# A change to a kernel

A Trainium2 kernel in raw Bass. Each change is traced through the code before it is run; then its result is given, and at the end why.

## The inputs

From the reference program:

~~~python
kernel_name = 'mk_xattn_ffn_d1_seqx_r8_8a40aa'
~~~

The reference program's inputs, by name, type and shape:

~~~text
x: float32 [4, 256, 128]
ctx_768: float32 [4, 256, 96]
L0_xattn_q_w: float32 [128, 128]
L0_xattn_q_b: float32 [128]
L0_xattn_kv_w: float32 [96, 256]
L0_xattn_kv_b: float32 [256]
L0_xattn_proj_w: float32 [128, 128]
L0_xattn_proj_b: float32 [128]
L0_ffn_ln1_w: float32 [128]
L0_ffn_ln2_w: float32 [128]
L0_ffn_Wq: float32 [128, 128]
L0_ffn_bq: float32 [128]
L0_ffn_Wk: float32 [128, 32]
L0_ffn_bk: float32 [32]
L0_ffn_Wv: float32 [128, 32]
L0_ffn_bv: float32 [32]
L0_ffn_qn_w: float32 [8]
L0_ffn_kn_w: float32 [8]
L0_ffn_Wg: float32 [8, 8]
L0_ffn_bg: float32 [8]
L0_ffn_Wo: float32 [128, 128]
L0_ffn_bo: float32 [128]
L0_ffn_Wr: float32 [128, 8]
L0_ffn_br: float32 [8]
L0_ffn_W1: float32 [8, 128, 512]
L0_ffn_b1: float32 [8, 512]
L0_ffn_W2: float32 [8, 256, 128]
L0_ffn_b2: float32 [8, 128]
~~~

## The kernel

This version passes the check below. Parts that the changes do not touch are left out, as marked.

~~~python
import numpy as np
import concourse.bass as bass
from concourse import mybir
from contextlib import ExitStack
B, T, C = 4, 256, 128
CD = 96
H, HD = 16, 8
G = 4
E, HID = 8, 256
P = 128
TT = T // P
NT = B * TT
QKV = C + 2 * G * HD
NPART = 3
ROWS = NPART * NPART * HD
KROWS = 96
MROWS = KROWS + 2
RING = 3
# ... lines 19 to 21 left out
HALF = H // 2
BEATS = H // 4 * TT
SCALE = HD ** -0.5
NEWTON = 3
ET = NT + E - 1
SKIP = 1 << 20
# ... lines 28 to 33 stand in the diff
C_QB, C_KB, C_LN1, C_LN2, C_QN, C_KN, C_BG, C_P, C_VB = 0, 1, 2, 3, 4, 5, 6, 7, 8
NCOL = C_VB + 1
N_I, N_BEF = 0, P
NNUM = N_BEF + E * E
R_PB, R_BQKV, R_BO, R_BR = 0, C, C + QKV, 2 * C + QKV
NROW = R_BR + E
def transformer(nc, x, ctxT, cols, rows, wq, wk, wv, wp, wqkv, wg, wo, wr, w1, w2, ident, tri, rope,
# ... lines 41 to 45 left out
    with ctx:
        NE = 2 * B
        def sb(name, shape, dt=fp32):
            return ctx.enter_context(nc.sbuf_tensor(name, shape, dt))
        def ps(name, cols):
            return ctx.enter_context(nc.psum_tensor(name, [P, cols], fp32))
        def sem(name):
            return ctx.enter_context(nc.semaphore(name))
        X = sb("X", [P, NT, C])
        CT = sb("CT", [CD, B * T])
        COL = sb("COL", [P, NCOL])
        ROW = sb("ROW", [P, NROW])
        WQ, WK, WV = sb("WQ", [C, C]), sb("WK", [CD, C]), sb("WV", [CD, C])
# ... lines 59 to 62 left out
        ID = sb("ID", [P, P])
        IDB = sb("IDB", [P, P], bf16)
        TRI = sb("TRI", [P, P])
# ... lines 66 to 68 left out
        NEGHALF = sb("NEGHALF", [P, 64])
# ... lines 70 to 72 left out
        NUM = sb("NUM", [P, NNUM])
        BEFB = sb("BEFB", [P, P], bf16)
        PARTB = sb("PARTB", [P, P], bf16)
        ONEB = sb("ONEB", [P, P], bf16)
# ... lines 77 to 79 left out
        VBT = sb("VBT", [C, P])
# ... lines 81 to 84 left out
        MV1 = sb("MV1", [P, NT, 2])
        ST = sb("ST", [P, NT, 6])
        SM1 = sb("SM1", [P, NT])
        XN = sb("XN", [P, NT, C])
        XNT = [sb(f"XNT{i}", [C, T]) for i in range(2)]
        QKF = [sb(f"QKF{i}", [P, 2, T]) for i in range(2)]
        R1 = [sb(f"R1{i}", [P, 2, T]) for i in range(2)]
        PT = [sb(f"PT{i}", [P, NPART, 2, T], bf16) for i in range(2)]
        QA = [sb(f"QA{i}", [P, H, T], bf16) for i in range(RING)]
        KA = [sb(f"KA{i}", [P, H, T], bf16) for i in range(RING)]
        VA = [sb(f"VA{i}", [P, TT, H, 32]) for i in range(B)]
        VB = [sb(f"VB{i}", [P, TT, G, 32]) for i in range(B)]
# ... lines 97 to 140 left out
        BASEB = sb("BASEB", [P, E], bf16)
# ... lines 142 to 144 left out
        NROOM = H * T // 2 // HROW
        HOMES = [words(A[e % RING]) for e, A in ((NE - 3, KA), (NE - 3, QA), (NE - 2, KA))]
        WJ = [VA[i][:, :, :, :].rearrange("p k h c -> p (k h c)")[:, 0:W1C] for i in range(WRING)]
        HJ = [sb(f"HJ{i}", [C, P]) for i in range(2)]
# ... lines 149 to 154 stand in the diff
        MX = [MXX[:, 512 * i:512 * i + 512] for i in range(2)]
        O = ps("O", 512)
# ... lines 157 to 171 stand in the diff
        va_zero = sem("va_zero")
        dve_step = sem("dve_step")
# ... lines 174 to 185 left out
        rstd1 = sem("rstd1")
        xn = sem("xn")
        xn_t = sem("xn_t")
        xnt = sem("xnt")
        qk_ps = sem("qk_ps")
        v_ps = sem("v_ps")
        va = sem("va")
# ... lines 193 to 200 stand in the diff
        k_out = [sem(f"k_out{c}") for c in range(NPART)]
        q_stacked = [sem(f"q_stacked{i}") for i in range(RING)]
        k_stacked = [sem(f"k_stacked{i}") for i in range(RING)]
# ... lines 204 to 285 left out
        def attention_at(now, behind=0.0):
# ... lines 287 to 297 left out
        def half_done(now, behind=0.0):
# ... lines 299 to 308 left out
        def routing(now, lag=0):
# ... lines 310 to 314 left out
        def rows_of(j, lo, hi):
            first = HROW * (j % NROOM)
# ... lines 317 to 337 left out
        def load_keys(queue, e, c):
            nk, k_e = (H, k_rows[e]) if e < B else (G, k2_rows[e - B])
            queue.wait_ge(k_out[c], 16 * (e + 1))
            queue.dma_start(KA[e % RING][c:ROWS:NPART, 0:nk, :].rearrange("p h t -> p (h t)"),
                            k_e[c].rearrange("i (d h) t -> (i d) (h t)", h=nk)).then_inc(k_stacked[e % RING], 16)
        @block.sync
        def _(sp):
            sp.dma_start(X[:, 0:TT, :], x[:, 0:TT, :]).then_inc(ld["x0"], 16)
            sp.dma_start(CT[:, 0:T], ctxT[:, 0:T]).then_inc(ld["ctx0"], 16)
            sp.dma_start(WK[:, :], wk).then_inc(ld["wk"], 16)
            sp.dma_start(COL[:, :], cols).then_inc(ld["cols"], 16)
            sp.dma_start(X[:, TT:NT, :], x[:, TT:NT, :]).then_inc(ld["x1"], 16)
            sp.dma_start(CT[:, T:B * T], ctxT[:, T:B * T]).then_inc(ld["ctx"], 16)
            sp.dma_start(WV[:, :], wv).then_inc(ld["wv"], 16)
            def ones_rows(i):
                sp.wait_ge(padded_k[i], 1)
                sp.wait_ge(padded_q[i], 1)
                sp.dma_start(KA[i][KROWS:MROWS, :, :].rearrange("p h t -> p (h t)").bitcast(fp32),
                             ones_row.broadcast_to([MROWS - KROWS, H * T // 2])).then_inc(ld["pad"], 16)
            def heads_of_k(e):
                return H if e < B else G
            def k_store(e, c):
                nk, k_e = heads_of_k(e), k_rows[e] if e < B else k2_rows[e - B]
                sp.dma_start(k_e[c].rearrange("i p t -> p i t"),
                             PT[e % 2][0:nk * HD, c, 1, None, :].broadcast_to([nk * HD, NPART, T])).then_inc(k_out[c], 16)
            def q_store(e, c):
                sp.dma_start(q_rows[e, c], PT[e % 2][:, c, 0, :]).then_inc(q_out[c], 16)
            def q_load(e, c):
                n = NPART * HD
                sp.wait_ge(q_out[c], 16 * (e + 1))
# ... lines 368 to 373 stand in the diff
                    q_store(e, c)
                    k_store(e, c)
            def stacks_in(e):
                if e >= RING:
                    sp.wait_ge(scores, halves_before(e - RING + 1, 0))
                for c in range(NPART):
# ... lines 380 to 397 left out
            for c, ready in enumerate((part1, part2, part3)):
                sp.wait_ge(ready, 1)
                k_store(0, c)
# ... lines 401 to 408 stand in the diff
            stack(1)
            ones_rows(2)
# ... lines 411 to 417 left out
            sp.dma_start(REV[:, :], revs.broadcast_to([P, E])).then_inc(ld["rev"], 16)
            sp.dma_start(NUM[:, :], numbers.broadcast_to([P, NNUM])).then_inc(ld["num"], 16)
            expert_weights(0)
            def fill_rooms(lo, hi):
                sp.wait_ge(fill_ready, FILLS // 2)
                sp.dma_start(rooms[lo * P:hi * P].rearrange("(p a k) c -> p a (k c)", p=P, k=FILLS),
                             FILL[:, None, :, :].rearrange("p a k c -> p a (k c)")
                             .broadcast_to([P, (hi - lo) // FILLS, FILLS * HROW])).then_inc(filled, 16)
# ... lines 426 to 436 left out
            sp.wait_ge(k_stacked[4 % RING], 16 * NPART * ring_uses(4))
# ... lines 438 to 465 left out
        def _(pool):
            n = [0]
            def link(ins):
                n[0] += 1
                ins.then_inc(pool_step, 1)
                pool.wait_ge(pool_step, n[0])
# ... lines 472 to 479 stand in the diff
                    last = pool.memset(words(A)[:, n * i:n * i + n], 0.0)
                last.then_inc(cleared, 1)
            def zero_values(V_, nh):
                link(pool.memset(V_[:, :, :, :], 0.0))
                v = V_[:, :, :, :].rearrange("p k (r s j) c -> p (k r) s j c", s=2, j=nh // 4)
                for s in range(2):
                    pool.memset(v[:, :, s, :, 16 + s:17 + s], 1.0).then_inc(va_zero, 1)
            def ln1_rstd(lo, hi):
                pool.wait_ge(mv1, hi // TT)
                rsqrt(SM1[:, lo:hi], MV1[:, lo:hi, 1], hi - lo, 1.0, 1e-5).then_inc(rstd1, (hi - lo) // TT)
            def split_rest(e):
                pool.wait_ge(part1, 2 * e + 2)
                pool.tensor_tensor(R1[e % 2][:, :, :], QKF[e % 2][:, :, :], PT[e % 2][:, 0, :, :],
                                   ALU.subtract).then_inc(rest1, 2)
            def split_last(e):
                pool.wait_ge(rest1, 2 * e + 2)
# ... lines 496 to 501 stand in the diff
            pool.wait_ge(ld["cols"], 16)
# ... lines 503 to 518 stand in the diff
            pool.tensor_scalar(BGH[:, :], COL[:, C_BG:C_BG + 1], 0.5, None, ALU.mult).then_inc(cst, 1)
            def causal_masks():
                pool.wait_ge(ld["tri"], 16)
                for j in range(4):
                    pool.tensor_copy(TRIB[:, j, :], TRI[:, :]).then_inc(cst, 1)
            def projected_bias(b):
                pool.wait_ge(pbv, 1)
                pool.tensor_tensor(XB[:, TT * b:TT * b + TT, :], X[:, TT * b:TT * b + TT, :],
                                   PBV[:, None, :].broadcast_to([P, TT, C]), ALU.add).then_inc(xb_ready, 1)
            def empty_rows(i):
# ... lines 529 to 542 stand in the diff
                pool.tensor_tensor(SM2[:, 2:4, t0:t0 + TT], SM2[:, 0:2, t0:t0 + TT],
                                   NEGHALF[:, 0:2 * TT].rearrange("p (a t) -> p a t", a=2), ALU.pow).then_inc(rstd2, 1)
            def normed_residual(b, t):
                pool.wait_ge(rstd2, b + 1)
                link(pool.tensor_scalar(Z[:, t, :], X1[:, TT * b + t, :], MV2[:, TT * b + t, 0:1],
                                        SM2[:, 2, TT * b + t:TT * b + t + 1], ALU.subtract, ALU.mult))
# ... lines 549 to 599 left out
            for now in TIMES:
# ... lines 601 to 627 left out
                if b is not None:
                    pool.wait_ge(xp, b + 1)
# ... lines 630 to 641 stand in the diff
                    causal_masks()
                    for b in range(B):
                        zero_values(VB[b], G)
                if now == 9:
                    routing_constants()
# ... lines 647 to 653 stand in the diff
                    for t in range(TT * b, TT * b + TT):
                        pool.indirect_dma_start(rooms, bass.IndirectOffsetOnAxis(PLACE[:, t:t + 1], 0),
# ... lines 656 to 660 left out
                    .then_inc(scattered, 16)
        @block.scalar
# ... lines 663 to 670 stand in the diff
                        act.wait_ge(q_out[c], 16 * (e - 1))
                        act.wait_ge(k_out[c], 16 * (e - 1))
                act.wait_ge(qkf, 2 * e + 2)
                act.activation(PT[e % 2][:, 0, :, :], QKF[e % 2][:, :, :], ACT.Copy).then_inc(part1, 2)
            def split_second(e):
                act.wait_ge(rest1, 2 * e + 2)
                act.activation(PT[e % 2][:, 1, :, :], R1[e % 2][:, :, :], ACT.Copy).then_inc(part2, 2)
            def first_part(a, n):
                act.wait_ge(qkf, n)
                act.activation(PT[0][:, 0, a, :], QKF[0][:, a, :], ACT.Copy).then_inc(part1, 1)
            def second_part(a, n):
                act.wait_ge(rest1, n)
                act.activation(PT[0][:, 1, a, :], R1[0][:, a, :], ACT.Copy).then_inc(part2, 1)
# ... lines 684 to 694 stand in the diff
                               bias=COL[:, C_KB:C_KB + 1]).then_inc(qkf, 2)
# ... lines 696 to 702 stand in the diff
                        V_[:, :, s, :, :], ACT.Copy)
                last.then_inc(va, 1)
# ... lines 705 to 707 left out
            def copy_expert(n):
# ... lines 709 to 713 left out
                act.activation(WJ[n % WRING][:, :], W1[:, :, :].rearrange("p e f -> p (e f)")
                               [:, bass.ds(expert * W1C, W1C)], ACT.Copy).then_inc(wj, 1)
# ... lines 716 to 730 left out
            def qkf_free(e):
                if e >= 2:
# ... lines 733 to 766 stand in the diff
                    e, hf = half
# ... lines 768 to 770 left out
                    act.activation(MTS[:, hf, :], MTB[0:2 * TT * HALF, 0:P], ACT.Copy).then_inc(mts, 1)
# ... lines 772 to 787 left out
                if b is not None:
# ... lines 789 to 791 left out
                    act.activation(OS[:, :], O[:, :], ACT.Copy).then_inc(o_sb, 1)
                b = at("ont", now)
                if b is not None:
# ... lines 795 to 800 left out
                    act.activation(ONT[:, :], MS[:, 0:T], ACT.Copy).then_inc(ont, 1)
                b = at("ht", now)
                if b is not None:
# ... lines 804 to 806 left out
                    act.activation(HT[:, :], MS[:, 0:T], ACT.Copy, scale=COL[:, C_LN1:C_LN1 + 1]).then_inc(ht, 1)
# ... lines 808 to 814 stand in the diff
                    act.activation(QKF[e % 2][0:G * HD, 1, :], MT[0:G * HD, T:2 * T], ACT.Copy,
                                   scale=COL[0:G * HD, C_KN:C_KN + 1]).then_inc(qkf, 2)
                    split_first(e)
                b = at("part2", now)
                if b is not None:
                    split_second(b + B)
                b = at("tanh", now)
                if b is not None:
# ... lines 823 to 826 left out
                    act.activation(TH[:, :], MS[:, 0:T], ACT.Tanh, bias=BGH[:, :], scale=0.5).then_inc(th, 1)
# ... lines 828 to 837 left out
                if b is not None:
# ... lines 839 to 841 left out
                    act.activation(XPT[:, :], MS[:, 0:T], ACT.Copy,
                                   scale=COL[:, C_LN2:C_LN2 + 1]).then_inc(xpt, 1)
                b = at("h2", now)
                if b is not None:
                    act.wait_ge(rstd3, b + 1)
                    for t in range(TT):
# ... lines 848 to 856 stand in the diff
                    expert_step(int(s))
        @block.vector
        def _(dve):
            n = [0]
            def link(ins):
                n[0] += 1
                ins.then_inc(dve_step, 1)
                dve.wait_ge(dve_step, n[0])
# ... lines 865 to 871 left out
            def maxima(e, k):
                heads, q, w = bank_of(e, k)
                g = banks_before(e) + k
                if k in (0, nbanks(e) // 2) and e:
                    dve.wait_ge(mhl, 2 * e - 1 + (k > 0))
                dve.wait_ge(mx_scores, g + 1)
                dve.tensor_reduce(out=NEGM[:, q, heads[0]:heads[-1] + 1],
                                  in_=MX[g % 2][:, 0:len(heads) * w].rearrange("p (h t) -> p h t", t=w),
                                  axis=AX.X, op=ALU.max, negate=True).then_inc(mx_taken, 1)
            def minus_maxima(e, half):
# ... lines 882 to 886 left out
                dve.tensor_tensor(MHL[:, half, 1, :, :], m, MHL[:, half, 0, :, :], ALU.subtract).then_inc(mhl, 1)
            def rest_part(a, n):
                dve.wait_ge(part1, n)
                dve.tensor_tensor(R1[0][:, a, :], QKF[0][:, a, :], PT[0][:, 0, a, :], ALU.subtract).then_inc(rest1, 1)
            def last_part(a, n):
                dve.wait_ge(rest1, n)
                dve.wait_ge(part2, n)
                dve.tensor_tensor(PT[0][:, 2, a, :], R1[0][:, a, :], PT[0][:, 1, a, :], ALU.subtract).then_inc(part3, 1)
# ... lines 895 to 909 left out
            def tiles_of_experts():
# ... lines 911 to 928 left out
                dve.tensor_scalar(ROWI[:, :], ROWJ[0:1, :], float(E * ROOM - 1), None, ALU.min).then_inc(rows_of_tiles, 1)
                dve.tensor_copy(EJI[:, :], EJ[0:1, :]).then_inc(experts_of, 1)
            def expert_step(s):
                if has_tile(s + 1):
# ... lines 933 to 936 left out
                    dve.tensor_scalar(HJ[n % 2][:, :], TRJ, COL[:, C_LN2:C_LN2 + 1], None, ALU.mult).then_inc(hj, 1)
# ... lines 938 to 951 left out
                if has_tile(s - 1):
                    n = s - 1
                    dve.wait_ge(y_ps, n + 1)
                    dve.tensor_tensor(rows_of(n, C, 2 * C), Y, rows_of(n, C, 2 * C), ALU.add).then_inc(done, 1)
            def ln1_stats(b):
                t0 = TT * b
                statistics(X[:, t0:t0 + TT, :], ST[:, t0:t0 + TT, :], MV1[:, t0:t0 + TT, :]).then_inc(mv1, 1)
            def ln1(b):
                dve.wait_ge(rstd1, b + 1)
                for t in range(TT * b, TT * b + TT):
# ... lines 962 to 969 stand in the diff
            ln1_stats(1)
            last_part(1, 1)
            ln1_stats(2)
# ... lines 973 to 988 stand in the diff
                    if b:
                        dve.wait_ge(on_t, b)
                    v = MS[:, :].rearrange("p (a c) -> p a c", c=32)
                    link(dve.reciprocal(RC[:, :, :], v[:, :, 16:18]))
                    dve.tensor_tensor(ON[:, :, :].rearrange("p a (s c) -> p a s c", s=2),
                                      v[:, :, 0:16].rearrange("p a (s c) -> p a s c", s=2),
                                      RC[:, :, :, None].broadcast_to([P, 16, 2, HD]), ALU.mult).then_inc(on, 1)
                b = at("x1", now)
                if b is not None:
# ... lines 998 to 1000 left out
                    dve.tensor_tensor(X1[:, t0:t0 + TT, :], MS[:, 0:T].rearrange("p (t c) -> p t c", t=TT),
                                      XB[:, t0:t0 + TT, :], ALU.add).then_inc(x1, 1)
# ... lines 1003 to 1007 left out
                    dve.tensor_tensor(SM2[:, 1, t0:t0 + TT], SM2[:, 1, t0:t0 + TT], var, ALU.add).then_inc(mv2, 1)
# ... lines 1009 to 1044 left out
                if b is not None:
# ... lines 1046 to 1053 left out
                    dve.tensor_tensor(QN[:, :, C:C + G * HD].rearrange("p t (c h) -> p t c h", c=HD),
                                      ROT[:, :, :, H:NH2],
                                      rq_[:, :, None, H:NH2].broadcast_to([P, TT, HD, G]), ALU.mult).then_inc(qn, 1)
# ... lines 1057 to 1064 left out
                if b is not None:
# ... lines 1066 to 1072 left out
                    dve.scalar_tensor_tensor(XP[:, :, :], MS[:, 0:T].rearrange("p (t c) -> p t c", t=TT), 0.5,
                                             ZB[:, TT * b:TT * b + TT, :], ALU.mult, ALU.add).then_inc(xp, 1)
                b = at("lg", now)
                if b is not None:
# ... lines 1077 to 1082 left out
                    link(dve.tensor_reduce(out=MXL[:, 0, :], in_=LG[:, :, :], axis=AX.X, op=ALU.max))
                    link(dve.tensor_tensor(EQ[:, :, :], LG[:, :, :],
                                           MXL[:, 0, :, None].broadcast_to([P, TT, E]), ALU.is_equal))
                    dve.wait_ge(ld["rev"], 16)
                    link(dve.tensor_tensor(EQ[:, :, :], EQ[:, :, :],
                                           REV[:, None, :].broadcast_to([P, TT, E]), ALU.mult))
# ... lines 1089 to 1095 stand in the diff
                b = at("place", now)
                if b is not None:
# ... lines 1098 to 1106 left out
        def _(pe):
            last_reader = {"MS": None, "MT": None}
            def take(bank, reader, count):
                if last_reader[bank]:
                    pe.wait_ge(*last_reader[bank])
# ... lines 1112 to 1114 left out
            def mm(out_, lhsT, rhs, start=True, stop=True, **kw):
                return nc.tensor.matmul(out_, lhsT, rhs, start=start, stop=stop, **kw)
            def transposes(done, src, w=C):
                for t in range(TT):
                    last = nc.tensor.transpose(MS[:, P * t:P * t + P], src[:, t, :], ID[:, :])
                last.then_inc(done, 1)
            def score_beat(e, i):
                u, kt = i // 2, i % 2
                g = BEATS * e + i
                if i % (BEATS // 2) == 0:
# ... lines 1125 to 1131 stand in the diff
                    h = 4 * u + 2 * half
                    if n >= SRING:
                        pe.wait_ge(probs, n - SRING + 1)
                    s_ = S[n % SRING]
                    if e < B:
                        for j in range(2):
                            last = mm(s_[:, T * j:T * j + T], ka[0:P, h + j, P * kt:P * kt + P], qa[0:P, h + j, :])
                    elif kt == 0:
                        last = mm(s_, ka[0:P, u, 0:P], qa[0:P, h:h + 2, :])
                    else:
                        last = mm(s_, ka[0:P, u, P:T], qa[0:P, 4 * u:4 * u + 4, P:T])
                    last.then_inc(scores, 1)
# ... lines 1144 to 1154 stand in the diff
                causal = e >= B
                for slot, h in enumerate(heads):
                    last = mm(m[:, w * slot:w * slot + w], qa[0:KROWS, h, P * q:P * q + P],
                              ka[0:KROWS, h if e < B else h // 4, 0:w],
# ... lines 1159 to 1165 stand in the diff
                last.then_inc(mx_scores, 1)
            def pv_beat(e, i):
                u, kt = i // 2, i % 2
                g = BEATS * e + i
# ... lines 1170 to 1176 stand in the diff
                        pe.wait_ge(o_sb, e)
# ... lines 1178 to 1182 left out
                for j in range(4):
                    V_ = VA[e][:, kt, 4 * u + j, :] if e < B else VB[e - B][:, kt, u, :]
                    last = mm(O[32 * j:32 * j + 32, T * r + q0:T * r + q0 + w], V_,
                              EX[g % PRING][:, w * j:w * j + w], start=s == 0 and kt == 0, stop=s == 1 and kt == 1,
# ... lines 1187 to 1193 stand in the diff
                    pe.wait_ge(summed, b)
                rank = MT[:, 0:TT * E].rearrange("p (t e) -> p t e", e=E)
                mm(rank, BEFB[:, :], OH[:, TT * b:TT * b + TT, :], stop=False, skip_group_check=True)
                mm(rank, ONEB[:, :], BASEB[:, None, :].broadcast_to([P, TT, E]), start=False, stop=False,
# ... lines 1198 to 1201 left out
                mm(rank[:, 1, :], ONEB[:, :], OH[:, TT * b, :], start=False, skip_group_check=True).then_inc(ranks, 1)
# ... lines 1203 to 1212 left out
            def expert_step(s):
# ... lines 1214 to 1216 left out
                if has_tile(s + 1):
# ... lines 1218 to 1221 left out
                    nc.tensor.transpose(TRJ, rows_of(n, 0, C), ID[:, :]).then_inc(tr_ps, 1)
# ... lines 1223 to 1232 left out
                if has_tile(s - 1):
# ... lines 1234 to 1239 left out
                    for c in range(2):
                        last = mm(Y, AJ[n % 2][:, P * c:P * c + P],
                                  W2F[:, bass.ds(expert[n] * (2 * C) + C * c, C)], start=c == 0, stop=c == 1)
                    last.then_inc(y_ps, 1)
            def filler(n, bank=O):
                for i in range(n):
                    mm(bank[:, :].rearrange("p (a t) -> p a t", t=P), IDB[:, :],
# ... lines 1247 to 1299 stand in the diff
                    pv_beat(*attention_at(now, 2.5))
                    if attention_at(now, 2.5) == (NE - 1, BEATS - 1):
                        filler(4, MX[1])
                half = half_done(now, 0.75)
                if half:
# ... lines 1305 to 1307 left out
                    if e == 0:
                        pe.wait_ge(cst, 2)
# ... lines 1310 to 1395 left out
                if b is not None:
                    if b == 0:
                        pe.wait_ge(ld["wg"], 16)
                    take_misc(th, b + 1)
                    pe.wait_ge(ont, b + 5)
# ... lines 1401 to 1409 stand in the diff
                if b is not None:
                    rank_tokens(b)
                    if b == B - 1:
                        count_tokens()
                        filler(42, MX[1])
# ... lines 1415 to 1423 left out
def layout(x, ctx_768, L0_xattn_q_w, L0_xattn_q_b, L0_xattn_kv_w, L0_xattn_kv_b, L0_xattn_proj_w,
# ... lines 1425 to 1447 left out
    rows = np.concatenate([L0_xattn_proj_b, joint(L0_ffn_bq, L0_ffn_bk, L0_ffn_bv), L0_ffn_bo,
# ... lines 1449 to 1473 left out
def program(nc, shapes):
    aps = [nc.dram_tensor(f"in_{k}", s, d, kind="ExternalInput").ap() for k, s, d in shapes]
    bf16 = mybir.dt.bfloat16
    q_rows = nc.dram_tensor("q_rows", [2 * B, NPART, H * HD, T], bf16, kind="Internal").ap()
    k_rows = nc.dram_tensor("k_rows", [B, NPART, NPART, H * HD, T], bf16, kind="Internal").ap()
# ... lines 1479 to 1490 left out
~~~

## The check

Each version is built for the chip and then run in the instruction-level simulator with its race detector on. The run must end, and the outputs must be finite and agree with the reference within bounds. A version can fail by a data race, a semaphore race, a deadlock, NaN or inf, wrong values, a read of memory that it has not written, or a refusal by the build. The simulator fills memory that was never written with NaN and refuses most reads of bytes that still belong to an earlier tile.

## Change 1, to the kernel above

~~~diff
--- before.py
+++ after.py
@@ -28,6 +28,8 @@
 ROOM = B * T // P
 HROW = 2 * C + 1
 FILLS = 4
+HEAD = 8
+QPAD = NPART * HD * (NPART - 1)
 W1_B = 2 * HID
 W1_R = W1_B + 2 * HID // P
 W1C = W1_R + C
@@ -149,6 +151,8 @@
         SJ = [sb(f"SJ{i}", [P, HID]) for i in range(2)]
         AJ = [sb(f"AJ{i}", [P, HID]) for i in range(2)]
         WARM = sb("WARM", [P, 1])
+        SELQ = sb("SELQ", [P, HALF, QPAD + ROWS], bf16)
+        SELK = sb("SELK", [P, HALF, NPART - 1 + ROWS], bf16)
         SS = ps("S", 512 * SRING)
         S = [SS[:, 512 * i:512 * i + 512] for i in range(SRING)]
         MXX = ps("MXX", 1024)
@@ -157,15 +161,20 @@
         MS = ps("MS", 512)
         MT = ps("MT", 512)
         MTB = MT[:, :].bitcast(bf16)
-        QKB = S + [MT]
+        QKB = [S[0], S[1], O, O]
+        NORMED = [MS[:, 0:T], O[:, 0:T], MS[:, 0:T], MS[:, T:2 * T]]
+        VALUES = [S[0][:, 0:T], S[0][:, T:2 * T], MS[:, 0:T], MS[:, T:2 * T]]
+        PAIRS = [MX[0], MX[1], MS[:, :], O[:, :], S[0], S[1], S[2], MT[:, :]]
         U = S[0:2]
         TRJ = S[2][:, 0:P]
         Y = O[:, 0:C]
         ld = {k: sem(f"ld_{k}") for k in ("x0", "x1", "ctx0", "ctx", "cols", "rows", "id", "wq", "wk", "wv", "wp", "wqkv",
                                           "tri", "rope", "wg", "wo", "wr", "w1", "w2", "rev", "num", "pad")}
         cst = sem("constants_ready")
-        route_cst = sem("route_cst")
-        vbt = sem("vbt")
+        pair_ps = sem("pair_ps")
+        pair_by_act = sem("pair_by_act")
+        pair_by_dve = sem("pair_by_dve")
+        selected = sem("selected")
         vb_ps = sem("vb_ps")
         pbv = sem("pbv")
         xb_ready = sem("xb_ready")
@@ -193,8 +202,6 @@
         vb = sem("vb")
         padded_q = [sem(f"padded_q{i}") for i in range(RING)]
         padded_k = [sem(f"padded_k{i}") for i in range(RING)]
-        neghalf = sem("neghalf")
-        k0_ps = sem("k0_ps")
         qkf = sem("qkf")
         part1, rest1, part2, part3 = sem("part1"), sem("rest1"), sem("part2"), sem("part3")
         q_out = [sem(f"q_out{c}") for c in range(NPART)]
@@ -368,6 +375,18 @@
                 sp.dma_start(QA[e % RING][n * c:n * c + n, :, :].rearrange("p h t -> p (h t)"),
                              q_rows[e, c].rearrange("(d h) t -> d (h t)", h=H)[:, None, :]
                              .broadcast_to([HD, NPART, H * T])).then_inc(q_stacked[e % RING], 16)
+            def later_heads_in():
+                for c in range(NPART):
+                    sp.wait_ge(k_out[c], 16)
+                    sp.dma_start(KA[0][c:ROWS:NPART, HALF:H, :].rearrange("p h t -> p (h t)"),
+                                 k_rows[0, c].rearrange("i (d h) t -> (i d) (h t)", h=H)[:, HALF * T:H * T])\
+                        .then_inc(k_stacked[0], 16)
+                n = NPART * HD
+                for c in range(NPART):
+                    sp.wait_ge(q_out[c], 16)
+                    sp.dma_start(QA[0][n * c:n * c + n, HALF:H, :].rearrange("p h t -> p (h t)"),
+                                 q_rows[0, c].rearrange("(d h) t -> d (h t)", h=H)[:, None, HALF * T:H * T]
+                                 .broadcast_to([HD, NPART, HALF * T])).then_inc(q_stacked[0], 16)
             def parts_out(e):
                 for c, ready in enumerate((part1, part2, part3)):
                     sp.wait_ge(ready, 2 * e + 2)
@@ -401,8 +420,7 @@
             for c, ready in enumerate((part1, part2, part3)):
                 sp.wait_ge(ready, 2)
                 q_store(0, c)
-            for c in range(NPART):
-                q_load(0, c)
+            later_heads_in()
             sp.dma_start(TRI[:, :], tri).then_inc(ld["tri"], 16)
             sp.dma_start(WP[:, :], wp).then_inc(ld["wp"], 16)
             ones_rows(1)
@@ -472,8 +490,7 @@
             def rsqrt(out_, in_, w, mult, eps):
                 link(pool.tensor_scalar(out_, in_, mult, eps, ALU.mult, ALU.add))
                 return pool.tensor_tensor(out_, out_, NEGHALF[:, 0:w], ALU.pow)
-            pool.memset(NEGHALF[:, :], -0.5).then_inc(neghalf, 1)
-            pool.wait_ge(neghalf, 1)
+            link(pool.memset(NEGHALF[:, :], -0.5))
             def clear_padding(A, cleared):
                 n = H * T // 8
                 for i in range(4):
@@ -496,6 +513,11 @@
                 pool.wait_ge(part2, 2 * e + 2)
                 pool.tensor_tensor(PT[e % 2][:, 2, :, :], R1[e % 2][:, :, :], PT[e % 2][:, 1, :, :],
                                    ALU.subtract).then_inc(part3, 2)
+            def ln1(b):
+                for t in range(TT * b, TT * b + TT):
+                    last = pool.tensor_scalar(XN[:, t, :], X[:, t, :], MV1[:, t, 0:1], SM1[:, t:t + 1],
+                                              ALU.subtract, ALU.mult)
+                last.then_inc(xn, 1)
             clear_padding(KA[0], padded_k[0])
             clear_padding(QA[0], padded_q[0])
             ln1_rstd(0, TT)
@@ -503,16 +525,22 @@
             pool.tensor_scalar(QBS[:, :], COL[:, C_QB:C_QB + 1], SCALE, None, ALU.mult).then_inc(cst, 1)
             for b in range(B - 1):
                 zero_values(VA[b], H)
-            ln1_rstd(TT, NT)
+            ln1_rstd(TT, 2 * TT)
             pool.wait_ge(ld["id"], 16)
             pool.tensor_copy(IDB[:, :], ID[:, :]).then_inc(cst, 1)
-            pool.tensor_copy(VBT[:, :], COL[:, C_VB:C_VB + 1].broadcast_to([C, P])).then_inc(vbt, 1)
-            zero_values(VA[3], H)
+            pool.tensor_copy(VBT[:, :], COL[:, C_VB:C_VB + 1].broadcast_to([C, P])).then_inc(cst, 1)
+            ln1_rstd(2 * TT, NT)
+            clear_padding(QA[1], padded_q[1])
+            pool.wait_ge(rstd1, B)
+            pool.wait_ge(xn, 2)
+            ln1(2)
             clear_padding(KA[1], padded_k[1])
             split_rest(1)
             split_last(1)
+            ln1(3)
+            zero_values(VA[3], H)
+            clear_padding(KA[2], padded_k[2])
             split_rest(2)
-            clear_padding(KA[2], padded_k[2])
             split_last(2)
             clear_padding(QA[2], padded_q[2])
             pool.tensor_scalar(QNS[:, :], COL[:, C_QN:C_QN + 1], SCALE, None, ALU.mult).then_inc(cst, 1)
@@ -529,14 +557,14 @@
                 link(pool.memset(FILL[:, 2 * i:2 * i + 2, 0:2 * C], 0.0))
                 pool.memset(FILL[:, 2 * i:2 * i + 2, 2 * C:HROW].bitcast(i32), SKIP).then_inc(fill_ready, 1)
             def routing_constants():
-                pool.tensor_scalar(BEFB[:, :], TRI[:, :], -1.0, 1.0, ALU.mult, ALU.min).then_inc(route_cst, 1)
-                pool.memset(ONEB[:, :], 1.0).then_inc(route_cst, 1)
-                pool.memset(PARTB[:, :], 1.0 / P).then_inc(route_cst, 1)
+                pool.tensor_scalar(BEFB[:, :], TRI[:, :], -1.0, 1.0, ALU.mult, ALU.min).then_inc(cst, 1)
+                pool.memset(ONEB[:, :], 1.0).then_inc(cst, 1)
+                pool.memset(PARTB[:, :], 1.0 / P).then_inc(cst, 1)
                 pool.wait_ge(ld["num"], 16)
-                pool.tensor_scalar(BASEB[:, :], NUM[:, N_I:N_I + E], float(ROOM), None, ALU.mult).then_inc(route_cst, 1)
+                pool.tensor_scalar(BASEB[:, :], NUM[:, N_I:N_I + E], float(ROOM), None, ALU.mult).then_inc(cst, 1)
                 for t in range(NT):
                     pool.tensor_scalar(HR[:, t, 2 * C:HROW].bitcast(i32), COL[:, C_P:C_P + 1], float(P * t), None,
-                                       ALU.add).then_inc(route_cst, 1)
+                                       ALU.add).then_inc(cst, 1)
             def ln2_rstd(b):
                 pool.wait_ge(mv2, b + 1)
                 t0 = TT * b
@@ -630,12 +658,11 @@
                     rms3(b)
                     pool.tensor_tensor(HR[:, TT * b:TT * b + TT, C:2 * C], X1[:, TT * b:TT * b + TT, :],
                                        XP[:, :, :], ALU.add).then_inc(rr, 1)
-                if now == 5.5:
+                if now == 7.5:
                     split_rest(3)
-                if now == 6.75:
                     split_last(3)
-                if now in range(9, 9 + B):
-                    projected_bias(int(now) - 9)
+                if now in range(10, 10 + B):
+                    projected_bias(int(now) - 10)
                 if now in range(13, 13 + FILLS // 2):
                     empty_rows(int(now) - 13)
                 if now == 8:
@@ -647,7 +674,7 @@
                 b = dispatch_at(now)
                 if b is not None:
                     pool.wait_ge(filled, 16 * ROOM)
-                    pool.wait_ge(route_cst, 4 + NT)
+                    pool.wait_ge(cst, 13 + NT)
                     pool.wait_ge(h2, b + 1)
                     pool.wait_ge(rr, b + 1)
                     pool.wait_ge(place, b + 1)
@@ -663,8 +690,8 @@
         def _(act):
             act.dma_start(ID[:, :], ident).then_inc(ld["id"], 16)
             act.dma_start(WQ[:, :], wq).then_inc(ld["wq"], 16)
-            act.wait_ge(neghalf, 1)
-            act.activation(WARM[:, :], NEGHALF[:, 0:1], ACT.Exp)
+            act.wait_ge(ld["id"], 16)
+            act.activation(WARM[:, :], ID[:, 0:1], ACT.Exp)
             def split_first(e):
                 if e >= 2:
                     for c in range(NPART):
@@ -684,11 +711,21 @@
             def normed_columns(b):
                 act.wait_ge(xn_t, b + 1)
                 if b >= 2:
-                    act.wait_ge(qk_ps, b - 1)
-                act.activation(XNT[b % 2][:, :], (MS, O)[b % 2][:, 0:T], ACT.Copy).then_inc(xnt, 1)
+                    act.wait_ge(qk_ps, b)
+                act.activation(XNT[b % 2][:, :], NORMED[b], ACT.Copy).then_inc(xnt, 1)
+            def pair_of_keys(n):
+                act.wait_ge(padded_k[0], 1)
+                act.wait_ge(pair_ps, n + 1)
+                act.activation(KA[0][0:ROWS, 2 * n:2 * n + 2, :].rearrange("p h t -> p (h t)"),
+                               PAIRS[n][0:ROWS, :], ACT.Copy).then_inc(pair_by_act, 1)
+            def pair_of_queries(n):
+                act.wait_ge(padded_q[0], 1)
+                act.wait_ge(pair_ps, HALF // 2 + n + 1)
+                act.activation(QA[0][0:ROWS, 2 * n:2 * n + 2, :].rearrange("p h t -> p (h t)"),
+                               PAIRS[HALF // 2 + n][0:ROWS, :], ACT.Copy).then_inc(pair_by_act, 1)
             def queries_and_keys(b):
                 qkf_free(b)
-                act.wait_ge(qk_ps, b + 1)
+                act.wait_ge(qk_ps, b + 2)
                 act.activation(QKF[b % 2][:, 0, :], QKB[b][:, 0:T], ACT.Identity,
                                bias=QBS[:, :], scale=SCALE)
                 act.activation(QKF[b % 2][:, 1, :], QKB[b][:, T:2 * T], ACT.Identity,
@@ -696,7 +733,7 @@
             def values(b):
                 act.wait_ge(v_ps, b + 1)
                 act.wait_ge(va_zero, 2 * b + 2)
-                V_ = (MX[0], MX[1], MS[:, :], O[:, :])[b][:, 0:T].rearrange("p (k s j c) -> p k s j c", s=2, j=4, c=HD)
+                V_ = VALUES[b].rearrange("p (k s j c) -> p k s j c", s=2, j=4, c=HD)
                 for s in range(2):
                     last = act.activation(
                         VA[b][:, :, :, 8 * s:8 * s + 8].rearrange("p t (r s j) c -> p (t r) s j c", s=2, j=4)[:, :, s, :, :],
@@ -733,34 +770,28 @@
                     act.wait_ge(rest1, 2 * e - 2)
                     act.wait_ge(part1, 2 * e - 2)
             act.wait_ge(ld["cols"], 16)
-            act.wait_ge(k0_ps, 1)
+            act.wait_ge(qk_ps, 1)
             act.activation(QKF[0][:, 1, :], MX[0][:, 0:T], ACT.Identity, bias=COL[:, C_KB:C_KB + 1]).then_inc(qkf, 1)
             first_part(1, 1)
             normed_columns(0)
             second_part(1, 1)
-            act.wait_ge(qk_ps, 1)
+            act.wait_ge(qk_ps, 2)
             act.wait_ge(cst, 1)
             act.activation(QKF[0][:, 0, :], QKB[0][:, 0:T], ACT.Identity, bias=QBS[:, :], scale=SCALE).then_inc(qkf, 1)
             first_part(0, 2)
             second_part(0, 2)
-            act.wait_ge(padded_k[0], 1)
-            for c in range(NPART):
-                load_keys(act, 0, c)
-            values(0)
-            values(1)
+            for n in range(HALF // 2):
+                pair_of_keys(n)
+            pair_of_queries(1)
             normed_columns(1)
-            normed_columns(2)
             queries_and_keys(1)
             split_first(1)
+            pair_of_queries(3)
             act.dma_start(ROW[:, :], rows.broadcast_to([P, NROW])).then_inc(ld["rows"], 16)
-            normed_columns(3)
+            values(0)
             split_second(1)
-            values(2)
-            values(3)
-            queries_and_keys(2)
-            split_first(2)
-            split_second(2)
-            queries_and_keys(3)
+            values(1)
+            normed_columns(2)
             for now in TIMES:
                 half = half_done(now, 1)
                 if half:
@@ -808,7 +839,7 @@
                 b = at("qkf", now)
                 if b is not None:
                     e = b + B
-                    act.wait_ge(cst, 4)
+                    act.wait_ge(cst, 5)
                     qkf_free(e)
                     act.wait_ge(qn_t, b + 1)
                     act.activation(QKF[e % 2][:, 0, :], MT[:, 0:T], ACT.Copy, scale=QNS[:, :])
@@ -848,9 +879,20 @@
                         last = act.activation(HR[:, TT * b + t, 0:C], XP[:, t, :], ACT.Copy, scale=SS3[:, 1, t:t + 1])
                     last.then_inc(h2, 1)
                 if now == 5.25:
+                    queries_and_keys(2)
+                    split_first(2)
+                    normed_columns(3)
+                if now == 6.25:
+                    split_second(2)
+                if now == 7:
+                    queries_and_keys(3)
                     split_first(3)
-                if now == 6.5:
+                if now == 7.75:
+                    values(2)
+                if now == 8.25:
                     split_second(3)
+                if now == 8.75:
+                    values(3)
                 if routing(now):
                     act.activation(WARM[:, :], COL[:, C_QB:C_QB + 1], ACT.Sigmoid)
                 for s in expert_steps(now):
@@ -962,8 +1004,24 @@
                     last = dve.tensor_scalar(XN[:, t, :], X[:, t, :], MV1[:, t, 0:1], SM1[:, t:t + 1],
                                              ALU.subtract, ALU.mult)
                 last.then_inc(xn, 1)
+            def pair_of_queries(n):
+                dve.wait_ge(padded_q[0], 1)
+                dve.wait_ge(pair_ps, HALF // 2 + n + 1)
+                dve.tensor_copy(QA[0][0:ROWS, 2 * n:2 * n + 2, :].rearrange("p h t -> p (h t)"),
+                                PAIRS[HALF // 2 + n][0:ROWS, :]).then_inc(pair_by_dve, 1)
+            def selections():
+                dve.wait_ge(ld["id"], 16)
+                of_head = ID[:, :].rearrange("p (d h) -> p h d", h=H)[:, 0:HALF, :]
+                dve.tensor_copy(SELQ[:, :, QPAD:QPAD + NPART * HD].rearrange("p h (d i) -> p h d i", i=NPART),
+                                of_head[:, :, :, None].broadcast_to([P, HALF, HD, NPART])).then_inc(selected, 1)
+                dve.tensor_copy(SELK[:, :, NPART - 1:NPART - 1 + ROWS].rearrange("p h (i d c) -> p h i d c", d=HD, c=NPART)
+                                [:, :, :, :, 0],
+                                of_head[:, :, None, :].broadcast_to([P, HALF, NPART, HD])).then_inc(selected, 1)
+            link(dve.memset(SELQ[:, :, :].rearrange("p h r -> p (h r)").bitcast(fp32), 0.0))
+            link(dve.memset(SELK[:, :, :].rearrange("p h r -> p (h r)").bitcast(fp32), 0.0))
             dve.wait_ge(ld["x0"], 16)
             ln1_stats(0)
+            selections()
             ln1(0)
             rest_part(1, 1)
             dve.wait_ge(ld["x1"], 16)
@@ -973,16 +1031,19 @@
             rest_part(0, 2)
             ln1_stats(3)
             last_part(0, 2)
-            for b in range(1, B):
-                ln1(b)
-            dve.memset(QA[1][P // 2:P, :, :].rearrange("p h t -> p (h t)").bitcast(fp32), 0.0).then_inc(padded_q[1], 1)
+            ln1(1)
+            pair_of_queries(0)
+            pair_of_queries(2)
+            for k in range(HEAD):
+                maxima(0, k)
             for now in TIMES:
                 half = half_done(now)
                 if half:
                     minus_maxima(*half)
                 e, banks = banks_at(now)
                 for kk in banks:
-                    maxima(e, kk)
+                    if e or kk >= HEAD:
+                        maxima(e, kk)
                 b = at("on", now)
                 if b is not None:
                     dve.wait_ge(o_t, b + 1)
@@ -1089,7 +1150,7 @@
                     link(dve.tensor_reduce(out=MXL[:, 1, :], in_=EQ[:, :, :], axis=AX.X, op=ALU.max))
                     dve.tensor_tensor(OH[:, TT * b:TT * b + TT, :], REV[:, None, :].broadcast_to([P, TT, E]),
                                       MXL[:, 1, :, None].broadcast_to([P, TT, E]), ALU.is_equal).then_inc(oh, 1)
-                if now == 5.5:
+                if now == 9.75:
                     dve.wait_ge(vb_ps, 1)
                     dve.wait_ge(ld["rows"], 16)
                     dve.tensor_tensor(PBV[:, :], MS[:, 0:C], ROW[:, R_PB:R_PB + C], ALU.add).then_inc(pbv, 1)
@@ -1125,7 +1186,8 @@
                     pe.wait_ge(m_rows[e % RING][i // (BEATS // 2)], 16 * ring_uses(e))
                 if (e, i) == (0, 0):
                     pe.wait_ge(ld["pad"], 16 * RING)
-                    pe.wait_ge(qkf, 2 * B)
+                    pe.wait_ge(va, 2)
+                    pe.wait_ge(qkf, 4)
                 qa, ka = QA[e % RING], KA[e % RING]
                 for half in range(halves(e, i)):
                     n = halves_before(e, i) + half
@@ -1144,11 +1206,14 @@
             def max_bank(e, k):
                 heads, q, w = bank_of(e, k)
                 g = banks_before(e) + k
-                if k == 0:
+                if k == (0 if e else HEAD):
                     pe.wait_ge(q_stacked[e % RING], 16 * NPART * ring_uses(e))
                     pe.wait_ge(k_stacked[e % RING], 16 * NPART * ring_uses(e))
-                    if e == 0:
-                        pe.wait_ge(va, 2)
+                if e == 0 and k < HEAD:
+                    pair = heads[0] // 2
+                    pe.wait_ge(pair_by_act, HALF // 2 + pair // 2 + 1 if pair % 2 else pair + 1)
+                    if pair % 2 == 0:
+                        pe.wait_ge(pair_by_dve, pair // 2 + 1)
                 if g >= 2:
                     pe.wait_ge(mx_taken, g - 1)
                 qa, ka, m = QA[e % RING], KA[e % RING], MX[g % 2]
@@ -1159,7 +1224,7 @@
                               stop=not causal, skip_group_check=causal, start=not causal or slot == 0)
                 if causal:
                     if e == B and k == 0:
-                        pe.wait_ge(cst, 8)
+                        pe.wait_ge(cst, 9)
                     nh = len(heads)
                     last = mm(m[:, 0:nh * w].rearrange("p (h t) -> p h t", t=w)[:, :, w - P:w], IDB[:, :],
                               TRIB[:, 0:nh, :], start=False, skip_group_check=True)
@@ -1170,7 +1235,8 @@
                 r, s = u // 2, u % 2
                 if i == 0:
                     if e < B:
-                        pe.wait_ge(va, B)
+                        pe.wait_ge(va, e + 1)
+                        pe.wait_ge(qkf, 2 * B)
                     else:
                         pe.wait_ge(vb, 2 * (e - B + 1))
                     if e:
@@ -1187,7 +1253,7 @@
                               tile_position=(0, 32 * j), skip_group_check=True)
                 last.then_inc(pv, 1)
             def rank_tokens(b):
-                pe.wait_ge(route_cst, 4)
+                pe.wait_ge(cst, 13)
                 take("MT", place, b + 1)
                 pe.wait_ge(oh, b + 1)
                 if b:
@@ -1247,53 +1313,74 @@
                        IDB[:, None, :].broadcast_to([P, 4, P]))
             def normed_columns(b):
                 pe.wait_ge(xn, b + 1)
-                if b >= 2:
-                    pe.wait_ge(xnt, b - 1)
                 for t in range(TT):
-                    last = nc.tensor.transpose((MS, O)[b % 2][:, P * t:P * t + P], XN[:, TT * b + t, :], ID[:, :])
+                    last = nc.tensor.transpose(NORMED[b][:, P * t:P * t + P], XN[:, TT * b + t, :], ID[:, :])
                 last.then_inc(xn_t, 1)
+            def keys(b):
+                mm(QKB[b][:, T:2 * T], WK[:, :], CT[:, T * b:T * b + T])
             def queries(b):
                 pe.wait_ge(xnt, b + 1)
                 mm(QKB[b][:, 0:T], WQ[:, :], XNT[b % 2][:, :]).then_inc(qk_ps, 1)
             def values(b):
-                if b >= 2:
-                    pe.wait_ge(xnt, b + 1)
                 for t in range(TT):
-                    last = mm((MX[0], MX[1], MS, O)[b][:, C * t:C * t + C], CT[:, T * b + P * t:T * b + P * t + P], WV[:, :])
+                    last = mm(VALUES[b][:, C * t:C * t + C], CT[:, T * b + P * t:T * b + P * t + P], WV[:, :])
                 last.then_inc(v_ps, 1)
+            def pair_of_keys(n):
+                for j in range(2):
+                    for c in range(NPART):
+                        pe.wait_ge((part1, part2, part3)[c], 1)
+                        last = mm(PAIRS[n][0:ROWS, T * j:T * j + T],
+                                  SELK[:, 2 * n + j, NPART - 1 - c:NPART - 1 - c + ROWS], PT[0][:, c, 1, :],
+                                  start=c == 0, stop=c == NPART - 1)
+                last.then_inc(pair_ps, 1)
+            def pair_of_queries(n):
+                for j in range(2):
+                    for c in range(NPART):
+                        pe.wait_ge((part1, part2, part3)[c], 2)
+                        first = QPAD - NPART * HD * c
+                        last = mm(PAIRS[HALF // 2 + n][0:ROWS, T * j:T * j + T],
+                                  SELQ[:, 2 * n + j, first:first + ROWS], PT[0][:, c, 0, :],
+                                  start=c == 0, stop=c == NPART - 1)
+                last.then_inc(pair_ps, 1)
             pe.wait_ge(ld["wk"], 16)
             pe.wait_ge(ld["ctx0"], 16)
-            mm(MX[0][:, 0:T], WK[:, :], CT[:, 0:T]).then_inc(k0_ps, 1)
+            mm(MX[0][:, 0:T], WK[:, :], CT[:, 0:T]).then_inc(qk_ps, 1)
             pe.wait_ge(ld["id"], 16)
             normed_columns(0)
             pe.wait_ge(ld["wq"], 16)
             queries(0)
+            pe.wait_ge(selected, 2)
+            for n in range(HALF // 2):
+                pair_of_keys(n)
+            pe.wait_ge(qkf, 2)
+            for n in range(3):
+                pair_of_queries(n)
+            pe.wait_ge(pair_by_act, 4)
+            normed_columns(1)
+            max_bank(0, 0)
             pe.wait_ge(ld["ctx"], 16)
-            for b in range(1, B):
-                mm(QKB[b][:, T:2 * T], WK[:, :], CT[:, T * b:T * b + T])
+            pe.wait_ge(pair_by_act, 5)
+            keys(1)
+            max_bank(0, 1)
+            queries(1)
+            max_bank(0, 2)
+            pair_of_queries(3)
+            max_bank(0, 3)
             pe.wait_ge(ld["wv"], 16)
-            pe.wait_ge(qkf, 1)
             values(0)
+            max_bank(0, 4)
+            max_bank(0, 5)
             values(1)
-            normed_columns(1)
+            max_bank(0, 6)
             normed_columns(2)
-            queries(1)
-            queries(2)
-            normed_columns(3)
-            values(2)
-            queries(3)
-            values(3)
-            last_reader["MS"] = (va, 3)
-            last_reader["MT"] = (qkf, 2 * B)
+            max_bank(0, 7)
+            last_reader["MS"] = (va, 4)
+            last_reader["MT"] = (pair_by_act, 6)
             for now in TIMES:
-                if now == 2:
-                    pe.wait_ge(cst, 2)
-                    pe.wait_ge(va, 4)
                 e, banks = banks_at(now)
                 for kk in banks:
-                    max_bank(e, kk)
-                    if e == 0 and now >= 2:
-                        filler(1)
+                    if e or kk >= HEAD:
+                        max_bank(e, kk)
                 if attention_at(now):
                     score_beat(*attention_at(now))
                 if attention_at(now, 2.5):
@@ -1401,9 +1488,26 @@
                     mm(MS[:, 0:T], WG[:, :], ONT[:, :]).then_inc(gate_ps, 1)
                     if b == B - 1:
                         filler(5, MX[1])
-                if now == 5.25:
+                if now == 4.75:
+                    pe.wait_ge(xnt, 2)
+                    keys(2)
+                if now == 5:
+                    queries(2)
+                if now == 5.5:
+                    normed_columns(3)
+                if now == 6:
+                    pe.wait_ge(qkf, 6)
+                    keys(3)
+                if now == 6.5:
+                    queries(3)
+                if now == 7:
+                    values(2)
+                if now == 8:
+                    pe.wait_ge(xnt, 4)
+                    values(3)
+                if now == 9.25:
                     take_misc(pbv, 1)
-                    pe.wait_ge(vbt, 1)
+                    pe.wait_ge(cst, 3)
                     pe.wait_ge(ld["wp"], 16)
                     mm(MS[:, 0:C], VBT[:, :], WP[:, :]).then_inc(vb_ps, 1)
                 b = at("rank", now)
~~~

### Trace

1. Hunks in diff order.
- Constants HEAD=8 and QPAD=48.
- SELQ and SELK added, bf16, 1920 and 1184 bytes per partition.
- PSUM maps QKB, NORMED, VALUES, PAIRS redrawn. Semaphores `pair_ps`, `pair_by_act`, `pair_by_dve`, `selected` added. `route_cst` and `vbt` folded into `cst`, `k0_ps` into `qk_ps`, `neghalf` dropped.
- SP: `later_heads_in` replaces the `q_load(0, c)` calls.
- Pool: `ln1(2)` and `ln1(3)`, reordered padding, splits moved.
- ACT: pair copies, new order, later work moved to `now` slots, `load_keys(act, 0, c)` gone.
- DVE: selections, two query pairs, eight maxima before the loop.
- PE: selection matmuls, eight early `max_bank` calls, batches 2 and 3 moved into the loop.

2. Is `cst` still counted right? All increments are Pool's: QBS 1, IDB 2, VBT 3, then QNS and BGH to 5, masks 6 to 9 at `now == 8`, BEFB 10, ONEB 11, PARTB 12, BASEB 13, then NT more. The waits 3, 5, 9, 13 and 13+NT match.

3. Is `qk_ps` still right? The first key projection gives 1 and `queries(b)` gives b+2. `queries_and_keys(b)` waits b+2. `normed_columns(b)` on ACT waits `qk_ps` b, which is `queries(b-2)`, the last reader of XNT[b%2]. It agrees.

4. Are the selections the stacked layout? For keys, SELK's ones sit at 2+3m and the slice starts at 2-c, so row r=c+3m, the same as `KA[...][c:ROWS:NPART]`. For queries, the ones begin at 48 and the slice at 48-24c, so rows 24c..24c+23 with d outer and i inner, as the broadcast load writes. Slice ends are 74 and 120, inside the tiles. DVE zeroes both with linked memsets before filling, and PE waits `selected` 2. Each half-bank group uses start at c=0 and stop at c=2, and j=0 ends before j=1 clears the bits. Operands are bf16 from SBUF, outputs PSUM fp32. Legal.

5. PSUM reuse of PAIRS. MX[0] held the first key projection; its ACT read precedes `first_part(1, 1)`, and PE waits `part1` 1. MS held NORMED[0]; `queries(0)` waited `xnt` 1. S[0] held QKB[0]; PE waits `qkf` 2. O, S[1] and S[2] have no earlier use here. `pe.wait_ge(pair_by_act, 4)` precedes `normed_columns(1)` into O, and 5 precedes `keys(1)` into S[1]. These close.

6. Early maxima. Even pairs wait `pair_by_act` p+1 and `pair_by_dve` p/2+1; odd pairs wait 5 or 6, which includes all four key pairs. `mx_taken` g-1 guards MX, and `max_bank(0, 0)` follows the ACT read of MX[0]. DVE reaches its maxima after queries 0 and 2, which PE issued before any max_bank. ACT reaches query pair 3 after `queries_and_keys(1)`, whose `queries(1)` is issued earlier on PE. No cycle.

7. `xn` has two writers, DVE for 1 and 2, Pool for 3 and 4. `pool.wait_ge(xn, 2)` orders them, and `pool.wait_ge(rstd1, B)` covers SM1. Pool's `split_last(1)` needs ACT's `split_second(1)`, which needs only Pool's own earlier `split_rest(1)`. It progresses.

8. VALUES. `VALUES = [S[0][:, 0:T], S[0][:, T:2 * T], MS[:, 0:T], MS[:, T:2 * T]]`. T=256 fp32 is 1 KiB, so values 0 and 1 share one 2 KiB bank; before, they had MX[0] and MX[1]. Can PE write values(1) while ACT reads values(0)? PE: `values(0)` raises `v_ps` to 1, then `max_bank(0, 4)`, `max_bank(0, 5)`, then `values(1)`. The function's waits were removed; its body is only
`last = mm(VALUES[b][:, C * t:C * t + C], ...)`.
The two max_banks wait `mx_taken` 3 and 4, raised by DVE, and pair counts already met or raised before ACT's values(0). None waits `va`.

9. ACT side: `act.wait_ge(v_ps, 1)` and `act.wait_ge(va_zero, 2)`, then two activations reading S[0][:, 0:T], over all 128 partitions, then `va` 1. The first PE wait on `va` is in score_beat (0, 0), `pe.wait_ge(va, 2)`, after both writes. DVE's maxima depend on PE and not on ACT's values. So no chain orders the ACT read of S[0] before PE's write of S[0][:, T:2T]. Columns are disjoint, but the Trainium skill's PSUM page says a TensorE write and a ScalarE read of one bank and quadrant collide even at disjoint columns, unarbitrated. The two intervening max_banks give distance in time, not order.

10. Same shape later: PE `values(2)` at `now == 7` into MS[:, 0:T], ACT reads it at 7.75; PE at `now == 8` waits only `xnt` 4 and writes MS[:, T:2T]. The printed lines give no wait on `va` 3. Lines left out may contain other waits, so this is weaker than step 9. By contrast `normed_columns(3)` follows `queries(2)`, which waited `xnt` 3, so MS is idle there.

11. O for batches 2 and 3: `keys(2)` waits `xnt` 2, `keys(3)` waits `qkf` 6, `pv_beat` waits `qkf` 2B. S ring: `va` 2, `qkf` 4, and `pair_by_dve` 2 from max_bank cover S[0] to S[2]. These close.

12. `later_heads_in` adds 48 to each stack semaphore, as the HEAD wait needs. Its order after the padding clear of KA[0] rests on lines left out. `ones_rows(2)` now waits on Pool work behind ACT's `split_second(2)` at 6.25; whether score_beat (0, 0) comes late enough depends on TIMES, which is left out. No verdict rests on either.

13. Weighing: values, counts and layouts hold. The unordered pair in step 9 is met first: ACT reading values(0) and PE writing values(1) in bank S[0]. It depends on detection at bank granularity; byte ranges do not overlap. A bank conflict on PSUM is the forecast, with the late MS pair second and a schedule deadlock a smaller possibility.

Verdict before the run: it fails with a data race (chance of passing: 38 in 100).

### Result

The version failed with a data race.

~~~text
PsumBankConflict: PSUM bank conflict (core 0): PE WRITE(S) and the earlier Activation READ(S) both use PSUM bank 0, partitions 0-31, and nothing orders them: the earlier instruction is Activation instruction #23 and engine PE is only synchronized with Activation instructions through #20.
Prior Instruction I-1115 : ACT Activation out=[dt.float32@VA0_set+136:[[1024, 128], [256, 4], [32, 4], [1, 8]]] in=[dt.float32@S_set+32:[[1536, 128], [64, 4], [1, 32]], 0, 1, 0] func=ActivationFunctionType.Copy  update:S[va]++1
Current Instruction I-3095 :  PE Matmult out=[dt.float32@S_set+256:[[1536, 128], [1, 128]]] in=[dt.float32@WV_set:[[128, 96], [1, 128]], dt.float32@CT_set+256:[[1024, 96], [1, 128]]] start_tensor_calc=True stop_tensor_calc=True tile_size=(128, 128) tile_position=(0, 0) 
~~~

## Trying a fix

Steps 9 and 10 found it. PE I-3095 writes S_set+256, values(1); ACT I-1115, instruction #23, still reads S_set+32, values(0). PE is synchronized only through #20. `va` 1 must precede values(1); by the same slip, `va` 3 must precede values(3) in MS.

~~~diff
--- before.py
+++ after.py
@@ -1323,4 +1323,6 @@
                 mm(QKB[b][:, 0:T], WQ[:, :], XNT[b % 2][:, :]).then_inc(qk_ps, 1)
             def values(b):
+                if b % 2:
+                    pe.wait_ge(va, b)
                 for t in range(TT):
                     last = mm(VALUES[b][:, C * t:C * t + C], CT[:, T * b + P * t:T * b + P * t + P], WV[:, :])
~~~

Each odd batch now waits until ACT has copied the even batch out of the same bank. ACT's `values(0)` needs only PE work issued before `values(1)`, so the first wait cannot close a cycle. The second waits on ACT's slot 7.75 from PE's slot 8, which likely holds too. The remaining risk is a hidden fault in the loop: `ld["pad"]` now depends on ACT's slot 6.25, and the start of attention rests on left-out lines. Chance of passing: 70 in 100.

The patched version passed the check.

The run confirms that the one wait in `values` clears the reported pair and that nothing deadlocks; the patched version was not run on a chip. It cures the fault and gives up the overlap of each odd batch's projection with ACT's even copy. The `va` 3 half was not run alone. Placing `VALUES[1]` in `S[2]`, whose query pair DVE has copied out by then, is another place, untested.

The forecast says that ACT's `values(0)` "needs only PE work issued before `values(1)`". It also needs Pool, through `act.wait_ge(va_zero, 2 * b + 2)`; that Pool work precedes and waits on neither batch of values. Its "likely holds" for slots 7.75 and 8 was a guess over left-out lines.

## Why change 1 failed

The deciding rule, in the message and the PSUM page of the Trainium skill, is that two engines may not share a bank and quadrant without order, even at disjoint columns. Before the change, values 0 and 1 lay in `MX[0]` and `MX[1]`, and values 2 and 3 in `MS` and `O`, so no two batches shared a bank.

On a chip, overlap of the two accesses raises PSUM_COLLISION and mostly returns wrong reads, by the skill page. Whether they overlap in a given execution is not run.

The trace in hindsight. Steps 8 and 9 decided it, with the right pair and bank.

Step 1 is inexact in saying that batches 2 and 3 moved into the loop on PE: `normed_columns(2)` stays before it. Nothing rested on that.

Step 7 is false in "needs only Pool's own earlier `split_rest(1)`", said of `split_second(1)`. `values(0)` stands before it on ACT's in-order queue, so `v_ps` 1 and `va_zero` 2 are needed too. The conclusion still holds on the printed lines, as neither wait depends on `split_last(1)`.

Step 10's second pair, `values(3)` written while ACT reads `values(2)` in MS, was reported by no run, so it is likely only. The patched version orders it with `va` 3.

Step 12 rested on left-out lines. The patched version's pass clears the doubts of that step for the simulator only.

To carry over. When PSUM outputs are repacked so that two of them share a bank and quadrant, check that accesses to it by two different engines are ordered, by a semaphore wait or a chain of waits. Here that is the second batch's PE write against the first batch's ACT read. Disjoint columns and intervening instructions do not supply that order.
